# A change to a kernel

A Trainium2 kernel in raw Bass. Each change is traced through the code before it is run; then its result is given, and at the end why.

## The inputs

From the reference program:

~~~python
kernel_name = 'mk_sandwich_d1_jaxref_r2_a8ec8b'
~~~

The reference program's inputs, by name, type and shape:

~~~text
L0_attn_x: float32 [8, 2048, 512]
L0_attn_Wq: float32 [512, 512]
L0_attn_bq: float32 [512]
L0_attn_Wk: float32 [512, 512]
L0_attn_bk: float32 [512]
L0_attn_Wv: float32 [512, 512]
L0_attn_bv: float32 [512]
L0_attn_Wo: float32 [512, 512]
L0_attn_bo: float32 [512]
L0_ffn_attn_mask: bool [2048, 2048]
L0_ffn_Wg: float32 [512, 16]
L0_ffn_Wq: float32 [16, 512, 64]
L0_ffn_bq: float32 [16, 64]
L0_ffn_Wkv: float32 [16, 512, 128]
L0_ffn_bkv: float32 [16, 128]
L0_ffn_Wo: float32 [16, 64, 512]
L0_ffn_bo: float32 [512]
L0_ffn_ln_g: float32 [512]
L0_ffn_ln_b: float32 [512]
~~~

## The kernel

This version passes the check below. Parts that the changes do not touch are left out, as marked.

~~~python
from contextlib import ExitStack
import concourse.bass as bass
from concourse import mybir
F32 = mybir.dt.float32
F32R = mybir.dt.float32r
ALU = mybir.AluOpType
ACT = mybir.ActivationFunctionType
AX = mybir.AxisListType
P = 128
B, S, E = 8, 2048, 512
H = 16
D = E // H
EC = E // P
NT = B * S // P
NV = NT // 2
EPS = 1e-5
SCALE = 1.0 / float(D) ** 0.5
OFF = -float(2 ** 100)
DMA = 16
def fused(nc, xa, xt, xr, wq, wk, wv, wo, wq0, wk0, wv0, bq, bk, bv, bo, ln_g, ln_b, v_d, x_d, out):
    with ExitStack() as ctx:
        def sb(name, shape, dt=F32):
            return ctx.enter_context(nc.sbuf_tensor(name, shape, dt))
        def sem(name):
            return ctx.enter_context(nc.semaphore(name))
        def bank(name):
            return ctx.enter_context(nc.psum_tensor(name, [P, E], F32))
# ... lines 28 to 30 left out
        wo_hi, wo_lo = sb("wo_hi", [P, EC, E], F32R), sb("wo_lo", [P, EC, E], F32R)
# ... lines 32 to 35 left out
        own = sb("own", [P, 2])
        g_row = sb("g_row", [P, E])
        b_row = sb("b_row", [P, E])
# ... lines 39 to 44 left out
        xT_hi = [sb(f"xT_hi{i}", [P, EC, P], F32R) for i in range(2)]
        xT_lo = [sb(f"xT_lo{i}", [P, EC, P], F32R) for i in range(2)]
        q_sb = sb("q_sb", [P, E])
        kT = [sb(f"kT{i}", [P, 32, H]) for i in range(2)]
        qT = [sb(f"qT{i}", [P, 32, H]) for i in range(2)]
        k_bd = sb("k_bd", [P, 2, 2, E])
        p_bd = sb("p_bd", [P, 2, 2, E])
        v_tok = [sb(f"v_tok{i}", [P, E]) for i in range(2)]
# ... lines 53 to 60 stand in the diff
        res = sb("res", [P, 2, 2, E])
        x1 = sb("x1", [P, 3, 2, E])
        z = sb("z", [P, 2, E])
        o_sb = sb("o_sb", [P, 2, 2, E])
        st = {k: sb(f"st{k}", [P, 2, 6]) for k in "XABC"}
        mv = {k: sb(f"mv{k}", [P, 2, 2]) for k in "ABC"}
        ve = {k: sb(f"ve{k}", [P, 2]) for k in "XABC"}
        rs = {k: sb(f"rs{k}", [P, 2, 2]) for k in "ABC"}
# ... lines 69 to 76 left out
        ps_v, ps_k, ps_q, ps_y = bank("ps_v"), bank("ps_k"), bank("ps_q"), bank("ps_y")
        ps_s = ctx.enter_context(nc.psum_tensor("ps_s", [P, 2, E], F32))
        ps_o = ctx.enter_context(nc.psum_tensor("ps_o", [P, 2, E], F32))
# ... lines 80 to 89 left out
        b_loaded = sem("b_loaded")
        consts = sem("consts")
        own_done = sem("own_done")
        y_done = sem("y_done")
        x_first = sem("x_first")
        x_loaded = [sem(f"x_loaded{i}") for i in range(2)]
        r_loaded = [sem(f"r_loaded{i}") for i in range(2)]
        stats_done = {k: sem(f"stats_done{k}") for k in "XABC"}
# ... lines 98 to 117 left out
        s_ready = sem("s_ready")
        o_ready = sem("o_ready")
# ... lines 120 to 122 left out
        vtok_done = sem("vtok_done")
# ... lines 124 to 128 left out
        sub_done = sem("sub_done")
        exp_done = sem("exp_done")
        total_done = sem("total_done")
# ... lines 132 to 134 left out
        ohi_done = sem("ohi_done")
        olo_done = sem("olo_done")
        lny_done = sem("lny_done")
        x1_done = sem("x1_done")
        lnx_done = sem("lnx_done")
        zg_done = sem("zg_done")
        z_done = sem("z_done")
        lnz_done = sem("lnz_done")
# ... lines 143 to 153 left out
        end_g = [sem(f"end_g{i}") for i in range(4)]
        end_z = [sem(f"end_z{i}") for i in range(4)]
        end_out = [sem(f"end_out{i}") for i in range(4)]
        raw = {"k": x1[:, 0:2, :, :].rearrange("p a b e -> p (a b) e"), "q": res[:, :, :, :].rearrange("p a b e -> p (a b) e"),
               "v": o_sb[:, :, :, :].rearrange("p a b e -> p (a b) e")}
        raw["o"] = raw["k"]
        w_0 = {"k": z[0:1, 0, :], "q": z[0:1, 1, :], "v": v_key[0][0:1, :, :].rearrange("p r d -> p (r d)")}
        w0_bank = {"k": ps_v[:, :], "q": ps_q[:, :], "v": ps_v[:, :]}
        w_b = {"k": x1[0:1, 2, 0, :], "q": x1[0:1, 2, 1, :], "v": v_key[1][0:1, :, :].rearrange("p r d -> p (r d)")}
        order = "kqvo"
        END = NT - 4
# ... lines 165 to 177 stand in the diff
        @block.sync
        def _(sp):
            def load_x(v):
                sp.dma_start(x_in[v % 2][:, :, :], xa[v]).then_inc(x_loaded[v % 2], DMA)
            def load_xt(v):
                sp.dma_start(x_t[v % 2][:, :, :, :], xt[v]).then_inc(xt_loaded[v % 2], DMA)
            def load_r(v):
                sp.dma_start(res[:, v % 2, :, :], xr[v]).then_inc(r_loaded[v % 2], DMA)
            def load_half(k, w, i):
                sp.dma_start(raw[k][:, halves[i], :], w[:, halves[i], :]).then_inc(w_loaded[k][i], DMA)
            def rows_store(v):
                sp.wait_ge(root_done["X"], v + 1)
                if v >= 4:
                    sp.wait_ge(mr_loaded[v % 2], DMA * (v // 2 - 1))
                sp.dma_start(x_d[v % 2], mr[v % 3][:, 0:2, :].rearrange("p k j -> p (k j)")).then_inc(mr_stored[v % 2], DMA)
            def rows_load(v):
# ... lines 194 to 199 left out
            def rows_of(v):
                rows_store(v)
                rows_load(v)
            def keys_out(t):
# ... lines 204 to 212 left out
            def probs_half_out(t):
# ... lines 214 to 222 left out
            def values_back(t):
                sp.wait_ge(v_stored[t % 2], DMA * (t // 2 + 1))
                if t >= 2:
                    sp.wait_ge(o_ready, t - 1)
                sp.dma_start(v_key[t % 2][:, :, :],
                             v_d[t % 2].rearrange("(r w) (h d) -> (w h) r d", w=8, d=D)).then_inc(v_moved[t % 2], DMA)
            def next_x(v):
                sp.wait_ge(stats_done["X"], 2 * (v - 1))
                load_x(v)
            def next_xt(v):
                if v == 2:
                    sp.wait_ge(first_low, 1)
                sp.wait_ge(xlo_done, 2 * v - 3)
                load_xt(v)
            def store(v):
                sp.wait_ge(out_done, 2 * (v + 1))
                sp.dma_start(out[v], o_sb[:, v % 2, :, :]).then_inc(stored[v % 2], DMA)
# ... lines 240 to 251 left out
            sp.wait_ge(w_split, 2)
            load_half("o", wo, 0)
            load_half("o", wo, 1)
            next_x(3)
            next_xt(2)
            keys_out(0)
            sp.dma_start(bo_row[:, :], bo.rearrange("(a f) -> a f", a=1).broadcast_to([P, E])).then_inc(b_loaded, DMA)
            sp.dma_start(g_row[:, :], ln_g.rearrange("(a f) -> a f", a=1).broadcast_to([P, E])).then_inc(b_loaded, DMA)
# ... lines 260 to 310 stand in the diff
            for i in range(2):
                sp.wait_ge(stored[i], (NV // 2 + 1) * DMA)
        @block.gpsimd
        def _(pool):
            def root(k, v, scale=1.0, eps=EPS):
                pool.wait_ge(aggr_done[k], 2 * (v + 1))
                nc.gpsimd.tensor_scalar(ve[k][:, :], mv[k][:, :, 1], scale, eps, ALU.mult, ALU.add).then_inc(var_done[k], 1)
                pool.wait_ge(var_done[k], v + 1)
                nc.gpsimd.tensor_tensor(rs[k][:, v % 2, :], ve[k][:, :], minus_half[:, :], ALU.pow).then_inc(root_done[k], 1)
            def x_root(v):
                pool.wait_ge(aggr_done["X"], 2 * (v + 1))
                nc.gpsimd.tensor_scalar(ve["X"][:, :], mr[v % 3][:, 1, :], 1.0, EPS, ALU.mult, ALU.add).then_inc(var_done["X"], 1)
                pool.wait_ge(var_done["X"], v + 1)
                nc.gpsimd.tensor_tensor(mr[v % 3][:, 1:4, :], ve["X"][:, :].unsqueeze(1).to_broadcast([P, 3, 2]), x_powers[:, :, :],
                                        ALU.pow).then_inc(root_done["X"], 1)
            def x_centre(t):
# ... lines 327 to 335 left out
            def x_low(t):
                pool.wait_ge(xhi_done, t + 1)
                nc.gpsimd.tensor_tensor(xT_lo[t % 2][:, :, :], x_t[t // 2 % 2][:, t % 2, :, :],
                                        xT_hi[t % 2][:, :, :].bitcast(F32), ALU.subtract).then_inc(xlo_done, 1)
            def low_o(i):
                pool.wait_ge(w_cast, 6 + i + 1)
                nc.gpsimd.tensor_tensor(wo_lo[:, halves[i], :], raw["o"][:, halves[i], :], wo_hi[:, halves[i], :].bitcast(F32),
                                        ALU.subtract).then_inc(w_split, 1)
            def x1_add(v, j):
                pool.wait_ge(lny_done, 2 * v + j + 1)
                nc.gpsimd.tensor_tensor(x1[:, v % 3, j, :], x1[:, v % 3, j, :], res[:, v % 2, j, :], ALU.add).then_inc(x1_done, 1)
            def z_add(v, j):
                pool.wait_ge(zg_done, 2 * v + j + 1)
                nc.gpsimd.tensor_tensor(z[:, j, :], z[:, j, :], b_row[:, :], ALU.add).then_inc(z_done, 1)
            def out_add(v, j):
                pool.wait_ge(lnz_done, 2 * v + j + 1)
                nc.gpsimd.tensor_tensor(o_sb[:, v % 2, j, :], o_sb[:, v % 2, j, :], x1[:, v % 3, j, :], ALU.add).then_inc(out_done, 1)
            def z_scale(v, j):
                pool.wait_ge(lnx_done, 2 * v + j + 1)
                nc.gpsimd.tensor_tensor(z[:, j, :], z[:, j, :], g_row[:, :], ALU.mult).then_inc(zg_done, 1)
            def end_root_of(k, t, scale=1.0, eps=EPS):
                i, n = t - END, "ABC".index(k) + 1
                pool.wait_ge(end_aggr[i], n)
                nc.gpsimd.tensor_scalar(end_ve[k][:, i:i + 1], end_mv[k][:, i, 1:2], scale, eps, ALU.mult, ALU.add).then_inc(end_var[i], 1)
                pool.wait_ge(end_var[i], n)
                nc.gpsimd.tensor_tensor(end_rs[k][:, i:i + 1], end_ve[k][:, i:i + 1], minus_half[:, 0:1], ALU.pow).then_inc(end_root[i], 1)
            def end_x_add(t):
                v, i = t // 2, t - END
                pool.wait_ge(end_scaled[i], 1)
                pool.wait_ge(r_loaded[v % 2], DMA * (v // 2 + 1))
                nc.gpsimd.tensor_tensor(x1_of(t), x1_of(t), res[:, v % 2, t % 2, :], ALU.add).then_inc(end_x[i], 1)
# ... lines 367 to 374 left out
            def normalise(t):
                pool.wait_ge(inv_done, t + 1)
                nc.gpsimd.tensor_tensor(probs[t % 2][:, :, :, :].rearrange("p i u k -> p (i u) k"),
                                        probs[t % 2][:, :, :, :].rearrange("p i u k -> p (i u) k"),
                                        inv[t % 2][:, :, :].rearrange("p i u -> p (i u)").unsqueeze(2).to_broadcast([P, 32, H]),
                                        ALU.mult).then_inc(norm_done, 1)
# ... lines 381 to 392 left out
            nc.gpsimd.affine_select(out=block_of[:, :, :], in_=block_of[:, :, :], compare_op=ALU.is_ge, fill=0.0,
                                    base=H - 1, pattern=[[32, 4], [H, 2]], channel_multiplier=-1).then_inc(consts, 1)
            nc.gpsimd.memset(k_bd[:, :, :, :], 0.0).then_inc(k_zeroed, 1)
            x_root(0)
            nc.gpsimd.memset(p_bd[:, :, :, :], 0.0).then_inc(p_zeroed, 1)
            x_low(1)
            x_root(1)
# ... lines 400 to 469 stand in the diff
            out_add(NV - 3, 1)
            end_root_of("A", END + 2)
            end_root_of("B", END + 1, 1.0 + EPS, EPS * EPS)
            end_z_add(END)
            end_x_add(END + 2)
            end_root_of("C", END + 1)
# ... lines 476 to 485 left out
        def _(dve):
# ... lines 487 to 493 left out
            def x_moments(v):
# ... lines 495 to 523 left out
            def k_turn(t):
                dve.wait_ge(k_ready, t + 1)
                if t >= 2:
                    dve.wait_ge(k_moved[t % 2], 4 * DMA * (t // 2))
                nc.vector.transpose(kT[t % 2][:, :, :].rearrange("p n h -> p h n"),
                                    k_bank.get(t, ps_k[:, :]).rearrange("p (h d) -> p h d", d=D)).then_inc(kT_done, 1)
            def q_turn(t):
                dve.wait_ge(q_put, t + 1)
                if t >= 2:
                    dve.wait_ge(s_ready, t - 1)
                nc.vector.transpose(qT[t % 2][:, :, :].rearrange("p n h -> p h n"),
                                    q_sb[:, :].rearrange("p (h d) -> p h d", d=D)).then_inc(qT_done, 1)
            def y_in(t):
# ... lines 537 to 542 left out
                nc.vector.tensor_tensor(x1_of(t), y_bank.get(t, ps_y[:, :]), bo_row[:, :], ALU.add).then_inc(y_done, 1)
            def y_stats(t):
                v = t // 2
                dve.wait_ge(y_done, t + 1)
                if v:
                    dve.wait_ge(aggr_done["A"], 2 * v)
                nc.vector.bn_stats(st["A"][:, t % 2, :], x1[:, v % 3, t % 2, :]).then_inc(stats_done["A"], 1)
# ... lines 550 to 571 stand in the diff
                if t >= 2:
                    dve.wait_ge(p_moved[t % 2], 4 * DMA * (t // 2))
                nc.vector.transpose(pT[t % 2][:, :, :], probs[t % 2][:, :, :, :].rearrange("p i u k -> p i (u k)")
                                    ).then_inc(pT_done, 1)
# ... lines 576 to 582 stand in the diff
                for j in range(2):
                    dve.wait_ge(x1_done, 2 * v + j + 1)
                    if v:
                        dve.wait_ge(aggr_done["B"], 2 * v)
                    nc.vector.bn_stats(st["B"][:, j, :], x1[:, v % 3, j, :]).then_inc(stats_done["B"], 1)
                moments("B", v)
            def z_stats(v):
                for j in range(2):
                    dve.wait_ge(z_done, 2 * v + j + 1)
                    if v:
                        dve.wait_ge(aggr_done["C"], 2 * v)
                    nc.vector.bn_stats(st["C"][:, j, :], z[:, j, :]).then_inc(stats_done["C"], 1)
                moments("C", v)
            def z_scale(v):
                for j in range(2):
                    dve.wait_ge(lnx_done, 2 * v + j + 1)
                    nc.vector.tensor_tensor(z[:, j, :], z[:, j, :], g_row[:, :], ALU.mult).then_inc(zg_done, 1)
            def end_sums(k, t):
                i, n = t - END, "ABC".index(k)
                if k == "A":
                    dve.wait_ge(y_done, t + 1)
                else:
                    dve.wait_ge(end_x[i] if k == "B" else end_z[i], 1)
                nc.vector.bn_stats(end_st[k][:, i, :], end_z_of[i] if k == "C" else x1_of(t)).then_inc(end_stats[i], 1)
# ... lines 607 to 613 left out
                nc.vector.tensor_scalar(x1_of(t), x1_of(t), end_mv["A"][:, i, 0:1], None, ALU.subtract).then_inc(end_lean[i], 1)
# ... lines 615 to 619 left out
                nc.vector.scalar_tensor_tensor(x1_of(t), x1_of(t), end_rs["A"][:, i:i + 1], res[:, v % 2, t % 2, :],
                                               ALU.mult, ALU.add).then_inc(end_x[i], 1)
# ... lines 622 to 628 left out
                nc.vector.scalar_tensor_tensor(end_z_of[i], x1_of(t), end_mv["B"][:, i, 0:1], g_row[:, :],
                                               ALU.subtract, ALU.mult).then_inc(end_g[i], 1)
# ... lines 631 to 634 left out
                nc.vector.scalar_tensor_tensor(end_z_of[i], end_z_of[i], end_rs["B"][:, i:i + 1], b_row[:, :],
                                               ALU.mult, ALU.add).then_inc(end_z[i], 1)
# ... lines 637 to 656 left out
            k_turn(0)
            low("v", 0, wv_hi, wv_lo)
            q_turn(0)
# ... lines 660 to 729 stand in the diff
            end_moments("A", END + 1)
            end_moments("B", END)
            y_in(END + 2)
            end_x_lean(END + 1)
            end_sums("A", END + 2)
# ... lines 735 to 741 stand in the diff
            y_in(END + 3)
            end_z_out(END + 1)
            end_sums("A", END + 3)
            end_sums("C", END + 1)
            end_moments("A", END + 3)
# ... lines 747 to 764 left out
            nc.vector.tensor_scalar(end_z_of[3], end_z_of[3], end_mv["C"][:, 3, 0:1], None, ALU.subtract).then_inc(end_lean[3], 1)
            dve.wait_ge(end_lean[3], 2)
            dve.wait_ge(end_root[3], 3)
            nc.vector.scalar_tensor_tensor(end_o_of[3], end_z_of[3], end_rs["C"][:, 3:4], x1_of(NT - 1), ALU.mult, ALU.add
                                           ).then_inc(end_out[3], 1)
        @block.scalar
        def _(act):
# ... lines 772 to 779 left out
            def scaled(dst, src, k, v, j):
                act.wait_ge(shift_done[k], 2 * (v + 1))
                return nc.scalar.activation(dst, src, ACT.Identity, bias=sh[k][:, v % 2, j:j + 1], scale=rs[k][:, v % 2, j:j + 1])
# ... lines 783 to 801 left out
            def cast(k, i, hi):
# ... lines 803 to 809 left out
            def q_in(t):
# ... lines 811 to 815 left out
            def v_in(t):
# ... lines 817 to 819 left out
                nc.scalar.activation(v_tok[t % 2][:, :], v_bank.get(t, ps_v[:, :]), ACT.Copy, scale=mr[t // 2 % 3][:, 2, t % 2:t % 2 + 1]
                                     ).then_inc(vtok_done, 1)
                act.wait_ge(vtok_done, t + 1)
                if t >= 2:
# ... lines 824 to 832 stand in the diff
                nc.scalar.activation(probs[t % 2][:, :, :, :], probs[t % 2][:, :, :, :], ACT.Exp, scale=SCALE
                                     ).then_inc(exp_done, 1)
            def probs_out(t):
                act.wait_ge(pT_done, t + 1)
                if t >= 2:
                    act.wait_ge(o_ready, t - 1)
# ... lines 839 to 844 left out
            def y_scaled(v):
                shift("A", v)
                for j in range(2):
                    scaled(x1[:, v % 3, j, :], x1[:, v % 3, j, :], "A", v, j).then_inc(lny_done, 1)
            def x1_scaled(v):
                shift("B", v)
                for j in range(2):
                    scaled(z[:, j, :], x1[:, v % 3, j, :], "B", v, j).then_inc(lnx_done, 1)
            def z_scaled(v):
                shift("C", v)
                if v >= 2:
                    act.wait_ge(stored[v % 2], DMA * (v // 2))
                for j in range(2):
                    scaled(o_sb[:, v % 2, j, :], z[:, j, :], "C", v, j).then_inc(lnz_done, 1)
            def probs_half_out(t):
                act.wait_ge(pT_done, t + 1)
                act.wait_ge(o_ready, t - 1)
                for c in range(2):
                    rows = slice(32 * c, 32 * c + 32)
# ... lines 864 to 894 left out
            q_in(0)
            cast("v", 1, wv_hi)
            act.wait_ge(rows_ready, 3)
            nc.scalar.copy(mr_row[1][:, :, :, :].rearrange("p n k j -> p (k j) n"), ps_y[:, :].rearrange("p (q n) -> p q n", n=P)
                           ).then_inc(rows_put, 1)
# ... lines 900 to 951 stand in the diff
            end_turn("C", END, 3, end_o_of[0], end_z_of[0])
            end_turn("C", END + 2, 2, end_o_of[2], end_z_of[2])
        @block.tensor
        def _(pe):
            def project(t, k, ps, w_hi, w_lo, ready):
                x_hi, x_lo = xT_hi[t % 2], xT_lo[t % 2]
                n = order.index(k)
                if t == 0:
                    for i, (x, w) in enumerate(((x_hi, w_hi), (x_lo, w_hi), (x_hi, w_lo))):
                        if i == 1:
                            pe.wait_ge(first_low, 1)
                        for e in range(EC):
                            if e % 2 == 0 and i != 1:
                                pe.wait_ge(w_split if i else w_cast, 2 * n + e // 2 + 1)
                            mm = nc.tensor.matmul(ps, x[:, e, :], w[:, e, :], start=i == 0 and e == 0, stop=i == 2 and e == EC - 1)
                else:
# ... lines 968 to 970 left out
                    for e in range(EC):
                        mm = nc.tensor.matmul(ps, x_lo[:, e, :], w_hi[:, e, :], start=False, stop=e == EC - 1)
                mm.then_inc(ready, 1)
            def keys(t):
# ... lines 975 to 981 left out
            def queries(t):
                if t == 0:
                    pe.wait_ge(w_even, 4)
                if t >= 2:
                    pe.wait_ge(q_put, 1 if t == 2 else t)
                project(t, "q", q_bank.get(t, ps_q[:, :]), wq_hi, wq_lo, q_ready)
            def values(t):
                if t == 0:
                    pe.wait_ge(w_even, 6)
                if t >= 2:
                    pe.wait_ge(vtok_done, 1 if t == 2 else t)
                if t == 1:
                    pe.wait_ge(rows_put, 1)
                project(t, "v", v_bank.get(t, ps_v[:, :]), wv_hi, wv_lo, v_ready)
# ... lines 996 to 1009 stand in the diff
                mm.then_inc(s_ready, 1)
# ... lines 1011 to 1038 stand in the diff
                    pe.wait_ge(w_split, 8)
                    pe.wait_ge(vtok_done, 2)
                o_hi, o_lo, to = oT_hi[t % 2], oT_lo[t % 2], y_bank.get(t, ps_y[:, :])
                for a in range(EC):
                    nc.tensor.matmul(to, o_hi[:, a, :], wo_hi[:, a, :], start=a == 0, stop=False)
                    nc.tensor.matmul(to, o_hi[:, a, :], wo_lo[:, a, :], start=False, stop=False)
                pe.wait_ge(olo_done, t + 1)
                for a in range(EC):
                    mm = nc.tensor.matmul(to, o_lo[:, a, :], wo_hi[:, a, :], start=False, stop=a == EC - 1)
                mm.then_inc(y_ready, 1)
            def rows(v, part, to):
                for i, q in enumerate(part):
                    mm = nc.tensor.matmul(to[:, i * P:(i + 1) * P], mr[v][:, q // 2, q % 2:q % 2 + 1].to_broadcast([P, P]),
# ... lines 1052 to 1067 left out
            keys(1)
            queries(0)
            pe.wait_ge(root_done["X"], 2)
            pe.wait_ge(dev_put, 2)
# ... lines 1072 to 1114 stand in the diff
    x_d = nc.dram_tensor("x_d", (2, P, 4), F32, kind="Internal").ap()
    fused(nc, xa, xt, xr, wq, wk, wv, wo, wq0, wk0, wv0, bq, bk, bv, bo, ln_g, ln_b, v_d, x_d, out)
def kernel(**inputs):
# ... lines 1118 to 1142 left out
~~~

## The check

Each version is built for the chip and then run in the instruction-level simulator with its race detector on. The run must end, and the outputs must be finite and agree with the reference within bounds. A version can fail by a data race, a semaphore race, a deadlock, NaN or inf, wrong values, a read of memory that it has not written, or a refusal by the build. The simulator fills memory that was never written with NaN and refuses most reads of bytes that still belong to an earlier tile.

## Change 1, to the kernel above

~~~diff
--- before.py
+++ after.py
@@ -53,8 +53,8 @@
         v_key = [sb(f"v_key{i}", [P, 16, D]) for i in range(2)]
         probs = [sb(f"probs{i}", [P, 16, 2, H]) for i in range(2)]
         pT = [sb(f"pT{i}", [P, 16, 32]) for i in range(2)]
-        top = sb("top", [P, 16, 2])
-        total = sb("total", [P, 16, 2])
+        top = [sb(f"top{i}", [P, 16, 2]) for i in range(2)]
+        total = [sb(f"total{i}", [P, 16, 2]) for i in range(2)]
         inv = [sb(f"inv{i}", [P, 16, 2]) for i in range(2)]
         oT_hi = [sb(f"oT_hi{i}", [P, EC, P], F32R) for i in range(2)]
         oT_lo = [sb(f"oT_lo{i}", [P, EC, P], F32R) for i in range(2)]
@@ -165,13 +165,19 @@
         end_z_of = [x_t[0][:, 0, :, :].rearrange("p e n -> p (e n)"), x_t[0][:, 1, :, :].rearrange("p e n -> p (e n)"),
                     x_in[0][:, 0, :], x_in[0][:, 1, :]]
         end_o_of = [o_sb[:, 0, 0, :], o_sb[:, 0, 1, :], x_in[1][:, 0, :], x_in[1][:, 1, :]]
-        y_bank = {NT - 3: ps_k[:, :], NT - 2: ps_q[:, :]}
+        y_bank = {END: ps_k[:, :], END + 1: ps_q[:, :], END + 3: ps_v[:, :]}
         def x1_of(t):
             return x1[:, t // 2 % 3, t % 2, :]
         halves = (slice(0, 2), slice(2, 4))
         k_bank, q_bank, v_bank = {1: ps_o[:, 0, :]}, {1: ps_o[:, 1, :]}, {1: ps_y[:, :]}
-        def tile(t):
-            return 0 <= t < NT
+        def half_of(t):
+            return slice(E // 2 * (t % 2), E // 2 * (t % 2) + E // 2)
+        def both(t):
+            return (t | 1) + 1
+        def mixed_in(t):
+            return ps_s[:, :, half_of(0)] if t == NT - 1 else ps_o[:, :, half_of(t)]
+        def mixed_by(t):
+            return NT - 1 if t == NT - 2 else both(t)
         def pair(v):
             return 0 <= v < NV
         block = ctx.enter_context(nc.Block())
@@ -260,51 +266,53 @@
             sp.dma_start(b_row[:, :], ln_b.rearrange("(a f) -> a f", a=1).broadcast_to([P, E])).then_inc(b_loaded, DMA)
             keys_out(1)
             values_back(0)
-            keys_out(2)
             values_back(1)
             rows_of(2)
-            values_back(2)
             sp.wait_ge(w_split, 4)
             load_r(0)
+            keys_out(2)
             next_x(4)
             next_xt(3)
-            rows_store(3)
             keys_out(3)
-            rows_load(3)
+            rows_of(3)
             load_r(1)
-            for s in range(4, NT - 2):
-                values_back(s - 1)
-                if s % 2 == 0:
-                    v = (s - 2) // 2
-                    if 2 <= v < NV:
-                        sp.wait_ge(x1_done, 2 * (v - 1))
-                        load_r(v)
-                    v = (s + 6) // 2
-                    if v < NV:
-                        next_x(v)
-                else:
-                    v = (s - 7) // 2
-                    if pair(v):
-                        store(v)
-                    v = (s + 3) // 2
-                    if v < NV:
-                        next_xt(v)
-                keys_out(s)
-                v = (s + 3) // 2
-                if s % 2 == 1 and v < NV:
-                    rows_of(v)
+            for p in range(2, NV - 1):
+                a, b = 2 * p, 2 * p + 1
+                values_back(a - 2)
+                values_back(b - 2)
+                if p - 2 >= 2:
+                    sp.wait_ge(x1_done, 2 * (p - 3))
+                    load_r(p - 2)
+                if p + 3 < NV:
+                    next_x(p + 3)
+                if pair(p - 5):
+                    store(p - 5)
+                keys_out(a)
+                if p + 2 < NV:
+                    next_xt(p + 2)
+                    rows_store(p + 2)
+                keys_out(b)
+                if p + 2 < NV:
+                    rows_load(p + 2)
+            values_back(NT - 4)
             values_back(NT - 3)
+            sp.wait_ge(x1_done, 2 * (NV - 4))
+            load_r(NV - 3)
+            store(NV - 6)
+            keys_out(NT - 2)
             sp.wait_ge(x1_done, 2 * (NV - 3))
             load_r(NV - 2)
-            keys_out(NT - 2)
+            probs_half_out(NT - 4)
+            keys_out(NT - 1)
+            probs_half_out(NT - 3)
+            store(NV - 5)
+            values_back(NT - 2)
+            values_back(NT - 1)
+            probs_half_out(NT - 2)
+            probs_half_out(NT - 1)
             sp.wait_ge(x1_done, 2 * (NV - 2))
             load_r(NV - 1)
-            values_back(NT - 2)
-            keys_out(NT - 1)
             store(NV - 4)
-            probs_half_out(NT - 2)
-            values_back(NT - 1)
-            probs_half_out(NT - 1)
             store(NV - 3)
             for t in range(END, NT):
                 end_store(t)
@@ -400,70 +408,80 @@
             x_centre(2)
             x_centre(3)
             x_low(2)
+            x_root(2)
+            x_low(3)
             normalise(0)
-            x_root(2)
-            low_o(0)
             normalise(1)
-            x_low(3)
-            low_o(1)
-            normalise(2)
             x_root(3)
             x_centre(4)
             x_low(4)
             x_centre(5)
-            for s in range(4, NT - 2):
-                v = (s - 4) // 2
-                if s % 2 == 0 and pair(v):
+            low_o(0)
+            low_o(1)
+            for p in range(2, NV - 1):
+                a, b = 2 * p, 2 * p + 1
+                v, u = p - 3, p - 4
+                x_centre(a + 2)
+                if pair(v):
                     root("A", v)
-                if s % 2 == 1 and tile(s + 1):
-                    x_low(s + 1)
-                if tile(s - 1):
-                    normalise(s - 1)
-                v = (s + 3) // 2
-                if s % 2 == 1 and v < NV:
-                    x_root(v)
-                if s % 2 == 0 and tile(s + 1):
-                    x_low(s + 1)
-                if tile(s + 2):
-                    x_centre(s + 2)
-                v = (s - 5) // 2
-                if s % 2 == 1 and pair(v):
+                x_low(b)
+                if pair(u):
+                    if u == 0:
+                        pool.wait_ge(b_loaded, 3 * DMA)
+                    z_add(u, 0)
+                if pair(v):
+                    pool.wait_ge(r_loaded[v % 2], DMA * (v // 2 + 1))
+                    x1_add(v, 0)
+                normalise(a - 2)
+                normalise(b - 2)
+                if pair(v):
+                    x1_add(v, 1)
+                if pair(u):
+                    z_add(u, 1)
+                x_low(a + 2)
+                if pair(v):
                     root("B", v, 1.0 + EPS, EPS * EPS)
-                    if v == 0:
-                        pool.wait_ge(b_loaded, 3 * DMA)
+                if p + 2 < NV:
+                    x_root(p + 2)
+                x_centre(b + 2)
+                if pair(u):
+                    root("C", u)
                     for j in range(2):
-                        z_add(v, j)
-                v = (s - 6) // 2
-                if s % 2 == 0 and pair(v):
-                    root("C", v)
-                v = (s - 4) // 2
-                if s % 2 == 0 and pair(v):
-                    pool.wait_ge(r_loaded[v % 2], DMA * (v // 2 + 1))
-                    for j in range(2):
-                        x1_add(v, j)
-                v = (s - 6) // 2
-                if s % 2 == 0 and pair(v):
-                    for j in range(2):
-                        out_add(v, j)
-            root("A", NV - 3)
+                        out_add(u, j)
+            v, u = NV - 4, NV - 5
+            root("A", v)
+            x_low(NT - 1)
+            z_add(u, 0)
+            pool.wait_ge(r_loaded[v % 2], DMA * (v // 2 + 1))
+            x1_add(v, 0)
+            normalise(NT - 4)
             normalise(NT - 3)
-            x_low(NT - 1)
-            pool.wait_ge(r_loaded[1], DMA * (NV // 2 - 1))
+            x1_add(v, 1)
+            z_add(u, 1)
+            root("B", v, 1.0 + EPS, EPS * EPS)
+            root("C", u)
             for j in range(2):
-                x1_add(NV - 3, j)
-            root("C", NV - 4)
-            root("B", NV - 3, 1.0 + EPS, EPS * EPS)
+                out_add(u, j)
+            v, u = NV - 3, NV - 4
             for j in range(2):
-                out_add(NV - 4, j)
-            z_scale(NV - 3, 0)
+                z_add(u, j)
             normalise(NT - 2)
-            z_scale(NV - 3, 1)
+            normalise(NT - 1)
+            root("A", v)
+            root("C", u)
+            pool.wait_ge(r_loaded[v % 2], DMA * (v // 2 + 1))
             for j in range(2):
-                z_add(NV - 3, j)
+                x1_add(v, j)
+            for j in range(2):
+                out_add(u, j)
+            root("B", v, 1.0 + EPS, EPS * EPS)
+            z_scale(v, 0)
+            z_scale(v, 1)
+            for j in range(2):
+                z_add(v, j)
             end_root_of("A", END)
-            normalise(NT - 1)
+            end_x_add(END)
             root("C", NV - 3)
-            end_x_add(END)
             out_add(NV - 3, 0)
             end_root_of("A", END + 1)
             end_root_of("B", END, 1.0 + EPS, EPS * EPS)
@@ -550,22 +568,22 @@
                 if t % 2 == 1:
                     moments("A", v)
             def less_top(t):
-                scores = ps_s[:, :, 0:E // 2].rearrange("p r (i k) -> p r i k", k=H)
-                tops = top[:, :, :].rearrange("p (r i) u -> p r (i u)", r=2)
-                dve.wait_ge(s_ready, t + 1)
+                scores = ps_s[:, :, half_of(t)].rearrange("p r (i k) -> p r i k", k=H)
+                tops = top[t % 2][:, :, :].rearrange("p (r i) u -> p r (i u)", r=2)
+                dve.wait_ge(s_ready, both(t))
                 nc.vector.tensor_reduce(tops, scores, AX.X, ALU.max).then_inc(top_done, 1)
                 dve.wait_ge(top_done, t + 1)
                 nc.vector.tensor_tensor(probs[t % 2][:, :, :, :].rearrange("p (r i) u k -> p r (i u) k", r=2), scores,
                                         tops.unsqueeze(3).to_broadcast([P, 2, 16, H]), ALU.subtract).then_inc(sub_done, 1)
             def weigh(t):
                 dve.wait_ge(exp_done, t + 1)
-                nc.vector.tensor_reduce(total[:, :, :].rearrange("p i u -> p (i u)"),
+                nc.vector.tensor_reduce(total[t % 2][:, :, :].rearrange("p i u -> p (i u)"),
                                         probs[t % 2][:, :, :, :].rearrange("p i u k -> p (i u) k"), AX.X, ALU.add
                                         ).then_inc(total_done, 1)
                 dve.wait_ge(total_done, 2 * t + 1)
-                nc.vector.reciprocal(total[:, :, :], total[:, :, :]).then_inc(total_done, 1)
+                nc.vector.reciprocal(total[t % 2][:, :, :], total[t % 2][:, :, :]).then_inc(total_done, 1)
                 dve.wait_ge(total_done, 2 * t + 2)
-                nc.vector.tensor_tensor(inv[t % 2][:, :, :], total[:, :, :], own[:, :].unsqueeze(1).to_broadcast([P, 16, 2]),
+                nc.vector.tensor_tensor(inv[t % 2][:, :, :], total[t % 2][:, :, :], own[:, :].unsqueeze(1).to_broadcast([P, 16, 2]),
                                         ALU.mult).then_inc(inv_done, 1)
             def p_turn(t):
                 dve.wait_ge(norm_done, t + 1)
@@ -576,7 +594,7 @@
             def o_low(t):
                 dve.wait_ge(ohi_done, t + 1)
                 nc.vector.tensor_tensor(oT_lo[t % 2][:, :, :].rearrange("p a (r n) -> p r a n", r=2),
-                                        ps_o[:, :, 0:E // 2].rearrange("p r (a n) -> p r a n", a=EC),
+                                        mixed_in(t).rearrange("p r (a n) -> p r a n", a=EC),
                                         oT_hi[t % 2][:, :, :].rearrange("p a (r n) -> p r a n", r=2).bitcast(F32),
                                         ALU.subtract).then_inc(olo_done, 1)
             def x1_stats(v):
@@ -660,70 +678,85 @@
             low("v", 1, wv_hi, wv_lo)
             k_turn(1)
             q_turn(1)
+            x_moments(2)
+            k_turn(2)
             less_top(0)
+            less_top(1)
             weigh(0)
-            x_moments(2)
-            p_turn(0)
-            k_turn(2)
-            less_top(1)
             weigh(1)
             q_turn(2)
+            p_turn(0)
             p_turn(1)
-            o_low(0)
-            less_top(2)
             x_moments(3)
-            weigh(2)
             k_turn(3)
-            p_turn(2)
             q_turn(3)
-            o_low(1)
-            y_in(0)
-            y_stats(0)
-            for s in range(4, NT - 2):
-                y_in(s - 3)
-                less_top(s - 1)
-                y_stats(s - 3)
-                weigh(s - 1)
-                k_turn(s)
-                p_turn(s - 1)
-                o_low(s - 2)
-                v = (s - 5) // 2
-                if s % 2 == 1 and pair(v):
+            for p in range(2, NV - 1):
+                a, b = 2 * p, 2 * p + 1
+                v, u = p - 3, p - 4
+                if pair(v):
+                    y_in(b - 6)
+                    y_stats(b - 6)
+                less_top(a - 2)
+                less_top(b - 2)
+                o_low(a - 4)
+                o_low(b - 4)
+                k_turn(a)
+                weigh(a - 2)
+                weigh(b - 2)
+                q_turn(a)
+                p_turn(a - 2)
+                p_turn(b - 2)
+                if pair(v):
                     x1_stats(v)
-                v = (s - 6) // 2
-                if s % 2 == 0 and pair(v):
-                    z_stats(v)
-                v = (s + 4) // 2
-                if s % 2 == 0 and v < NV:
-                    x_moments(v)
-                q_turn(s)
-                v = (s - 5) // 2
-                if s % 2 == 1 and pair(v):
+                k_turn(b)
+                if p + 2 < NV:
+                    x_moments(p + 2)
+                y_in(a - 4)
+                y_stats(a - 4)
+                if pair(u):
+                    z_stats(u)
+                q_turn(b)
+                if pair(v):
                     z_scale(v)
+            v, u = NV - 4, NV - 5
+            y_in(NT - 7)
+            y_stats(NT - 7)
+            less_top(NT - 4)
+            less_top(NT - 3)
+            o_low(NT - 6)
+            o_low(NT - 5)
+            k_turn(NT - 2)
+            weigh(NT - 4)
+            weigh(NT - 3)
+            q_turn(NT - 2)
+            p_turn(NT - 4)
+            p_turn(NT - 3)
+            k_turn(NT - 1)
+            x1_stats(v)
+            z_stats(u)
+            q_turn(NT - 1)
+            z_scale(v)
+            less_top(NT - 2)
+            less_top(NT - 1)
+            y_in(NT - 6)
+            weigh(NT - 2)
+            weigh(NT - 1)
+            o_low(NT - 4)
+            y_stats(NT - 6)
+            p_turn(NT - 2)
+            p_turn(NT - 1)
+            o_low(NT - 3)
             y_in(NT - 5)
-            less_top(NT - 3)
             y_stats(NT - 5)
-            weigh(NT - 3)
-            k_turn(NT - 2)
-            p_turn(NT - 3)
-            z_stats(NV - 4)
-            q_turn(NT - 2)
-            o_low(NT - 4)
-            x1_stats(NV - 3)
-            k_turn(NT - 1)
-            less_top(NT - 2)
-            weigh(NT - 2)
-            o_low(NT - 3)
-            q_turn(NT - 1)
-            p_turn(NT - 2)
+            v, u = NV - 3, NV - 4
+            z_stats(u)
             y_in(END)
-            less_top(NT - 1)
             end_sums("A", END)
+            x1_stats(v)
             end_moments("A", END)
-            weigh(NT - 1)
-            z_stats(NV - 3)
-            p_turn(NT - 1)
             o_low(NT - 2)
+            o_low(NT - 1)
+            z_stats(v)
             y_in(END + 1)
             end_sums("A", END + 1)
             end_sums("B", END)
@@ -735,7 +768,6 @@
             end_x_out(END + 1)
             end_moments("A", END + 2)
             end_sums("B", END + 1)
-            o_low(NT - 1)
             end_moments("B", END + 1)
             end_z_scaled(END)
             end_z_lean(END + 1)
@@ -824,9 +856,9 @@
                     act.wait_ge(v_moved[t % 2], DMA * (t // 2))
                 nc.scalar.dma_start(v_d[t % 2], v_tok[t % 2][:, :]).then_inc(v_stored[t % 2], DMA)
             def o_high(t):
-                act.wait_ge(o_ready, t + 1)
+                act.wait_ge(o_ready, mixed_by(t))
                 nc.scalar.activation(oT_hi[t % 2][:, :, :].rearrange("p a (r n) -> p r a n", r=2),
-                                     ps_o[:, :, 0:E // 2].rearrange("p r (a n) -> p r a n", a=EC), ACT.Copy
+                                     mixed_in(t).rearrange("p r (a n) -> p r a n", a=EC), ACT.Copy
                                      ).then_inc(ohi_done, 1)
             def exponent(t):
                 act.wait_ge(sub_done, t + 1)
@@ -900,52 +932,70 @@
             q_in(1)
             x_high(2)
             v_in(0)
+            v_in(1)
+            x_high(3)
             exponent(0)
-            v_in(1)
-            cast("o", 0, wo_hi)
-            cast("o", 1, wo_hi)
-            probs_out(0)
             exponent(1)
             q_in(2)
-            x_high(3)
+            v_in(2)
+            probs_out(0)
             probs_out(1)
-            v_in(2)
-            o_high(0)
-            exponent(2)
             q_in(3)
-            o_high(1)
-            probs_out(2)
             x_high(4)
             v_in(3)
-            for s in range(4, NT - 1):
-                x_high(s + 1)
-                o_high(s - 2)
-                exponent(s - 1)
-                v = (s - 4) // 2
-                if s % 2 == 0:
+            cast("o", 0, wo_hi)
+            x_high(5)
+            cast("o", 1, wo_hi)
+            for p in range(2, NV - 1):
+                a, b = 2 * p, 2 * p + 1
+                v, u = p - 3, p - 4
+                o_high(a - 4)
+                o_high(b - 4)
+                exponent(a - 2)
+                exponent(b - 2)
+                if pair(v):
                     y_scaled(v)
-                probs_out(s - 1)
-                q_in(s)
-                v_in(s)
-                v = (s - 5) // 2
-                if s % 2 == 1 and pair(v):
+                q_in(a)
+                v_in(a)
+                x_high(a + 2)
+                probs_out(a - 2)
+                probs_out(b - 2)
+                if pair(v):
                     x1_scaled(v)
-                v = (s - 6) // 2
-                if s % 2 == 0 and pair(v):
-                    z_scaled(v)
-            x1_scaled(NV - 3)
+                q_in(b)
+                if pair(u):
+                    z_scaled(u)
+                v_in(b)
+                x_high(b + 2)
+            v, u = NV - 4, NV - 5
+            o_high(NT - 6)
+            o_high(NT - 5)
+            exponent(NT - 4)
+            exponent(NT - 3)
+            y_scaled(v)
+            q_in(NT - 2)
+            v_in(NT - 2)
+            probs_half_out(NT - 4)
+            probs_half_out(NT - 3)
+            q_in(NT - 1)
+            x1_scaled(v)
+            z_scaled(u)
             exponent(NT - 2)
+            o_high(NT - 4)
+            exponent(NT - 1)
             o_high(NT - 3)
-            q_in(NT - 1)
+            v_in(NT - 1)
+            v, u = NV - 3, NV - 4
             probs_half_out(NT - 2)
-            exponent(NT - 1)
-            v_in(NT - 1)
+            probs_half_out(NT - 1)
+            y_scaled(v)
+            z_scaled(u)
             o_high(NT - 2)
+            o_high(NT - 1)
+            x1_scaled(v)
             end_turn("A", END, 1, x1_of(END), x1_of(END))
             z_scaled(NV - 3)
-            probs_half_out(NT - 1)
             end_turn("B", END, 2, end_z_of[0], x1_of(END))
-            o_high(NT - 1)
             end_turn("A", END + 2, 1, x1_of(END + 2), x1_of(END + 2))
             act.wait_ge(stored[0], DMA * (NV // 2 - 1))
             end_turn("C", END + 1, 1, end_o_of[1], end_z_of[1])
@@ -996,14 +1046,15 @@
             def scores(t):
                 pe.wait_ge(qT_done, t + 1)
                 pe.wait_ge(k_moved[t % 2], 4 * DMA * (t // 2 + 1))
-                if t:
+                if t % 2 == 0 and t:
                     pe.wait_ge(sub_done, t)
+                to = ps_s[:, :, half_of(t)]
                 for a in range(4):
                     for c in range(4):
                         n = 8 * a + 2 * c
                         for r in range(2):
                             half = slice(64 * r, 64 * r + 64)
-                            mm = nc.tensor.matmul(ps_s[32 * c:32 * c + 32, r, a * 64:a * 64 + 64],
+                            mm = nc.tensor.matmul(to[32 * c:32 * c + 32, r, a * 64:a * 64 + 64],
                                                   qT[t % 2][half, n:n + 2, :].rearrange("p n h -> p (n h)"),
                                                   k_bd[half, t % 2, :, n * H:n * H + 32], start=True, stop=True,
                                                   tile_position=(64 * r, 32 * c), skip_group_check=True)
@@ -1011,28 +1062,33 @@
             def mixed(t):
                 pe.wait_ge(v_moved[t % 2], DMA * (t // 2 + 1))
                 pe.wait_ge(p_moved[t % 2], 4 * DMA * (t // 2 + 1))
-                if t:
-                    pe.wait_ge(olo_done, t)
-                else:
+                if t == 0:
                     pe.wait_ge(kT_done, 2)
                     pe.wait_ge(q_put, 2)
+                elif t == NT - 1:
+                    pe.wait_ge(sub_done, NT)
+                elif t % 2 == 0:
+                    pe.wait_ge(olo_done, t)
+                to = mixed_in(t)
                 for a in range(4):
                     for g in range(4):
                         n = 8 * (g // 2) + 2 * a + g % 2
                         for r in range(2):
                             half = slice(64 * r, 64 * r + 64)
-                            mm = nc.tensor.matmul(ps_o[32 * g:32 * g + 32, r, a * 64:a * 64 + 64],
+                            mm = nc.tensor.matmul(to[32 * g:32 * g + 32, r, a * 64:a * 64 + 64],
                                                   v_key[t % 2][half, 4 * g + a, :], p_bd[half, t % 2, :, 32 * n:32 * n + 32],
                                                   start=True, stop=True, tile_position=(64 * r, 32 * g), skip_group_check=True)
                 mm.then_inc(o_ready, 1)
             def output(t):
                 pe.wait_ge(ohi_done, t + 1)
-                if t == NT - 3:
+                if t == END:
                     pe.wait_ge(kT_done, NT)
-                elif t == NT - 2:
+                elif t == END + 1:
                     pe.wait_ge(q_put, NT)
-                elif t == NT - 1:
-                    pe.wait_ge(y_done, END + 1)
+                elif t == END + 2:
+                    pe.wait_ge(y_done, END)
+                elif t == END + 3:
+                    pe.wait_ge(vtok_done, NT)
                 elif t:
                     pe.wait_ge(y_done, t)
                 else:
@@ -1072,43 +1128,50 @@
             rows(1, range(4), ps_y)
             queries(1)
             values(0)
-            scores(0)
             values(1)
             keys(2)
+            scores(0)
             scores(1)
             queries(2)
             values(2)
-            mixed(0)
-            scores(2)
             keys(3)
             queries(3)
-            mixed(1)
-            output(0)
             values(3)
-            output(1)
-            for s in range(4, NT - 2):
-                scores(s - 1)
-                mixed(s - 2)
-                keys(s)
-                queries(s)
-                values(s)
-                output(s - 2)
+            for p in range(2, NV - 1):
+                a, b = 2 * p, 2 * p + 1
+                scores(a - 2)
+                scores(b - 2)
+                mixed(a - 4)
+                mixed(b - 4)
+                keys(a)
+                queries(a)
+                values(a)
+                keys(b)
+                output(a - 4)
+                queries(b)
+                values(b)
+                output(b - 4)
+            scores(NT - 4)
             scores(NT - 3)
-            mixed(NT - 4)
+            mixed(NT - 6)
+            mixed(NT - 5)
             keys(NT - 2)
             queries(NT - 2)
             values(NT - 2)
             keys(NT - 1)
+            queries(NT - 1)
+            output(NT - 6)
             scores(NT - 2)
+            scores(NT - 1)
+            mixed(NT - 4)
             mixed(NT - 3)
-            queries(NT - 1)
+            values(NT - 1)
+            output(NT - 5)
             output(NT - 4)
-            scores(NT - 1)
-            values(NT - 1)
+            output(NT - 3)
             mixed(NT - 2)
-            output(NT - 3)
+            mixed(NT - 1)
             output(NT - 2)
-            mixed(NT - 1)
             output(NT - 1)
 def build(nc, xa, xt, xr, wq, wk, wv, wo, wq0, wk0, wv0, bq, bk, bv, bo, ln_g, ln_b, out):
     v_d = nc.dram_tensor("v_d", (2, P, E), F32, kind="Internal").ap()
~~~

### Trace

1. The diff, hunk by hunk.
   - `top` and `total` become two-slot lists.
   - `y_bank` is remapped. `half_of`, `both`, `mixed_in` and `mixed_by` appear, and `tile` goes.
   - The SP, Pool, DVE, ACT and PE schedules go from one tile `s` per trip to a pair of tiles `a=2p, b=2p+1` per trip, with new prologues and tails.
   - `less_top` reads half of `ps_s` and waits `s_ready` for both tiles. `weigh` uses `total[t % 2]`.
   - `o_high` and `o_low` read `mixed_in(t)`.
   - `scores` and `mixed` write halves, with fewer `sub_done` and `olo_done` waits.
   - `output` has new end waits.
   - `z`, `x1`, `res` and `o_sb` keep their shapes, and the functions using them are not edited.

2. Constants: NT = 128, NV = 64, END = 124. The loop runs p = 2..62, so a = 4..124. `top` and `total` each grow by 16*2*4 = 128 bytes per partition, which is small. The pieces written per matmul stay inside one bank: `to[..., r, a*64:a*64+64]` on a 256-column half ends at column 256 or 512.

3. Can `scores(t)` for odd t overwrite a half still in use? `if t % 2 == 0 and t: pe.wait_ge(sub_done, t)` for t=4 needs tiles 0..3 subtracted. `scores(5)` follows on PE and overwrites half 1, last used by tile 3. The wait covers it. `less_top(4)` waits `both(4)` = 6, so PE writes of tile 5 have ended before DVE reads the bank. Closed.

4. `mixed`: t=4 waits `olo_done >= 4`, covering tiles 2 and 3, and tile 5 follows. `o_high(4)` waits `o_ready >= 6`. At the end, `mixed(127)` goes to `ps_s` half 0 after `sub_done >= 128`, and `o_high(126)` waits only 127, since tile 127 is in other banks. PE writes against readers are closed.

5. Do the readers of `ps_o` meet? ACT runs `o_high(a-4)` then `o_high(b-4)`. DVE's `o_low(a-4)` waits only `ohi_done >= a-3`. So DVE can read half 0 of both banks while ACT reads half 1 of the same banks. The Trainium skill's PSUM page counts two different engines reading one bank and quadrant as a collision. This is possible on the chip. Whether the check flags read against read is not shown, so the verdict need not rest on it.

6. Is the first pair trip free of a stall? `less_top(0)` needs `s_ready >= 2`. `scores(0)` and `scores(1)` follow `keys(2)`, which has `x_low(2)` early on Pool. `v_in(1)` precedes `exponent(0)`, `values_back(0)` and `values_back(1)` precede `keys_out(2)`, and `q_in(2)` follows `exponent(1)` while `queries(2)` follows `scores(1)`. No cycle appears in printed lines; the waits inside `keys` and `keys_out` are left out.

7. A middle trip, p=10 (a=20, b=21, v=7, u=6). Pool's `normalise(18)` needs `weigh(18)`, which DVE reaches after `k_turn(20)`. DVE's `p_turn(18)` follows, then `x1_stats(7)` needs both `x1_add(7, j)`, which are already ahead of `root("B", 7)` on Pool. `x_root(12)` needs `x_moments(12)`, after `k_turn(21)`, which needs `keys_out(19)` from the previous trip. SP's `rows_store(12)` waits on that root, and nothing before it needs `keys_out(21)`. No cycle is seen.

8. Residual buffers: `load_r(8)` at p=10 waits `x1_done >= 14`, so pairs 0..6 are added and slot 0, last used by pair 6, is free. The tail loads 61, 62 and 63 with waits 120, 122 and 124, which is the same rule. `store(p-5)` runs to 57 in the loop, and the tail has 58, 59, 60 and 61. Closed.

9. `x_t`: `next_xt(p+2)` waits `xlo_done >= 2p+1`. Tile 0 is on `first_low`, so tiles 1..2p+1 make 2p+1 increments. Closed.

10. Next `z`, a single buffer: `z = sb("z", [P, 2, E])`, indexed only by j. Its life for pair v is: ACT `x1_scaled(v)` writes (`scaled(z[:, j, :], x1[...], "B", v, j)`), DVE `z_scale(v)` multiplies in place, Pool `z_add(v, j)` adds in place, DVE `z_stats(v)` reads, ACT `z_scaled(v)` reads into `o_sb`. Pair v+1 may enter only after `z_scaled(v)`. Does the new ACT order keep that?

11. In the removed loop, s=5 gave `x1_scaled(0)`, s=6 gave `z_scaled(0)` and s=7 gave `x1_scaled(1)`, so ACT order put the read of pair 0 ahead of the write of pair 1. In the new loop v = p-3 and u = p-4, and the ACT body has `x1_scaled(v)`, then `q_in(b)`, then `z_scaled(u)`. At p=3, `x1_scaled(0)` writes z. At p=4, `x1_scaled(1)` writes z again and only afterwards comes `z_scaled(0)`. The order is inverted on each trip from p=4 to p=62, and in the tail for `x1_scaled(60)` and `z_scaled(59)`.

12. Could a wait still separate them? The body of `shift` is left out. Even if `shift("B", 1)` waited for every earlier reader on DVE and Pool, `z_scaled(0)` sits behind `x1_scaled(1)` on the same queue, so no wait can put its read first. The value it reads is pair 1's, where pair 0's is needed.

13. Is it also unordered? DVE's `z_scale(1)` waits only `lnx_done, 2 * v + j + 1`, that is 3 and 4, both produced by `x1_scaled(1)`. It then writes z in place. ACT's `z_scaled(0)` reads the same bytes after `shift("C", 0)` and has no printed wait on `zg_done` of pair 1. DVE's `z_scale(1)` has no wait on `lnz_done`, which `z_scaled(0)` raises. At p=4 DVE does pass `z_stats(0)` before `z_scale(1)`, but that orders only DVE's own read. The DVE write and the ACT read of `z` are therefore not ordered.

14. A second pair: DVE `z_stats(0)` at p=4 follows `x1_stats(1)` on its queue. `root("B", 1)` on Pool can complete after `x1_stats(1)` alone. So, as far as printed waits show, `x1_scaled(1)` may write z while `bn_stats` of pair 0 reads it. `z_add(0, j)` on Pool stands before `root("B", 1)`, so that part is earlier.

15. The tail is better: `z_scaled(60)` precedes `x1_scaled(61)`, which agrees with a single buffer. The fault is in the loop and the first tail pair.

16. Weighing: the `z` inversion is certain on every schedule and is met first at p=4. With the race detector on, the unordered ACT and DVE accesses to `z` (steps 13 and 14) should be reported before outputs are compared. Wrong values would follow from step 12 if they were not reported. The `ps_o` read overlap of step 5 points the same way. The forecast is a data race on `z`.

Verdict before the run: it fails with a data race (chance of passing: 3 in 100).

### Result

The version failed with a data race.

~~~text
PsumBankConflict: PSUM bank conflict (core 0): DVE READ(ps_o) and the earlier Activation READ(ps_o) both use PSUM bank 6, partitions 0-31, and nothing orders them: the earlier instruction is Activation instruction #55 and engine DVE is only synchronized with Activation instructions through #54.
Prior Instruction I-11051 : ACT Activation wait:S[o_ready]>=2 out=[dt.float32r@oT_hi1_set:[[512, 128], [64, 2], [128, 4], [1, 64]]] in=[dt.float32@ps_o_set+256:[[1024, 128], [512, 2], [1, 256]], 0, 1, 0] func=ActivationFunctionType.Copy  update:S[ohi_done]++1
Current Instruction I-5021 : DVE TensorTensor wait:S[ohi_done]>=1 out=[dt.float32r@oT_lo0_set:[[512, 128], [64, 2], [128, 4], [1, 64]]] in=[dt.float32@ps_o_set:[[1024, 128], [512, 2], [1, 256]], dt.float32@oT_hi0_set:[[512, 128], [64, 2], [128, 4], [1, 64]]] op=AluOpType.subtract  update:S[olo_done]++1
~~~

## Trying a fix

Step 5 found this fault. ACT #55 is `o_high(1)` (`o_ready >= 2`, `ps_o` +256); DVE is `o_low(0)`, whose `ohi_done >= 1` covers only #54. Both read bank 6. `o_low` needs the pair's count while both tiles are in `ps_o`; `mixed_by(t)` supplies it, and gives 127 for `t` = 126 in the split last pair.

~~~diff
--- before.py
+++ after.py
@@ -593,5 +593,5 @@
                                     ).then_inc(pT_done, 1)
             def o_low(t):
-                dve.wait_ge(ohi_done, t + 1)
+                dve.wait_ge(ohi_done, mixed_by(t))
                 nc.vector.tensor_tensor(oT_lo[t % 2][:, :, :].rearrange("p a (r n) -> p r a n", r=2),
                                         mixed_in(t).rearrange("p r (a n) -> p r a n", a=EC),
@@ -961,9 +961,9 @@
                 probs_out(a - 2)
                 probs_out(b - 2)
+                if pair(u):
+                    z_scaled(u)
                 if pair(v):
                     x1_scaled(v)
                 q_in(b)
-                if pair(u):
-                    z_scaled(u)
                 v_in(b)
                 x_high(b + 2)
@@ -979,6 +979,6 @@
             probs_half_out(NT - 3)
             q_in(NT - 1)
+            z_scaled(u)
             x1_scaled(v)
-            z_scaled(u)
             exponent(NT - 2)
             o_high(NT - 4)
@@ -1165,7 +1165,7 @@
             scores(NT - 1)
             mixed(NT - 4)
+            output(NT - 5)
             mixed(NT - 3)
             values(NT - 1)
-            output(NT - 5)
             output(NT - 4)
             output(NT - 3)
~~~

Waiting for both `o_high` calls separates the `ps_o` readers. Two hidden faults are mended too: `z_scaled(u)` now precedes `x1_scaled(v)` (steps 10 to 14), and `output(123)` precedes `mixed(125)`, so `o_high(125)` and `o_low(125)` cannot overwrite `oT_hi[1]` and `oT_lo[1]` early. The printed waits show no cycle: `y_in(122)` precedes `o_low(124)`, and `z_stats(u)` needs nothing from `x1_scaled(v)`. Left-out waits and a further hidden race remain the risk; a pass is likelier than not. Chance of passing: 70 in 100.

The patched version passed the check.

The run confirms that the four hunks together pass; it was not run on a chip. `mixed_by(t)` cures the reported race and gives up only the overlap of an even tile's `o_low` with the odd tile's `o_high`. For `t` = 126 `mixed_by(t)` gives 127, the tile's own count and not the pair's; that is enough, because tile 127 is in `ps_s`. The two `z_scaled` moves and the `output(NT - 5)` move follow from printed order, but no run tested any of them alone, so no run shows that the check needs them. The move puts `output(123)` ahead of `mixed(125)` and `values(127)`.

## Why change 1 failed

The rule that decides the case is in the message and in the Trainium skill's PSUM page: different engines may not touch one bank and quadrant together, reads against reads included.

Before the change `mixed(t)` waited `olo_done, t` and `o_high(t)` waited `o_ready, t + 1`. `o_high(1)` therefore came after `o_low(0)`.

A run on a chip would be at risk: that page measured a ScalarE read with a VectorE read raising `PSUM_COLLISION`, with mostly wrong data returned.

The trace in hindsight. Right outcome, but ranked on another cause: step 5 described the reported pair exactly, then set it aside; the result settles its doubt about read against read.

Step 16 forecasts another race: the `z` inversion begins at p=4, but the `ps_o` overlap is met earlier, at p=2.

The `z` fault of steps 10 to 14 follows from the printed order. The patched version mends it, but no run reported it.

The trace missed a tail fault: in the failing version `o_high(125)` can rewrite `oT_hi[1]` after `mixed(125)`, though PE issues `output(123)` later. The patched version reorders these; no run reported this fault either.

Step 6 rests partly on left-out waits.

To carry over. When two tiles are packed into halves of one PSUM bank, any two accesses by different engines that share the bank and a quadrant need an order between them, in either direction, reads against reads included. A wait for the other engine's read of the same half does not order its later read of the other half.
